# A change to a kernel

A Trainium2 kernel in raw Bass. Each change is traced through the code before it is run; then its result is given, and at the end why.

## The inputs

From the reference program:

~~~python
kernel_name = 'mk_xattn_ffn_d4_seqx_r8_5fcd25'
~~~

The reference program's inputs, by name, type and shape:

~~~text
x: float32 [8, 100, 128]
ctx_1024: float32 [8, 1444, 128]
mask_BxS2_bk0: bool [8, 1444]
mask_BxSxS2_if1: int32 [8, 100, 1444]
L0_xattn_Wq: float32 [128, 128]
L0_xattn_bq: float32 [128]
L0_xattn_Wkv: float32 [256, 128]
L0_xattn_bkv: float32 [256]
L0_xattn_gq: float32 [16, 8]
L0_xattn_gk: float32 [16, 8]
L0_xattn_Wo: float32 [128, 128]
L0_xattn_bo: float32 [128]
L0_ffn_gate_w: float32 [8, 128]
L0_ffn_w13_weight: float32 [8, 512, 128]
L0_ffn_w2_weight: float32 [8, 128, 256]
L1_xattn_Wq: float32 [128, 1024]
L1_xattn_Wk: float32 [128, 1024]
L1_xattn_Wv: float32 [128, 1024]
L1_xattn_Wo: float32 [1024, 128]
L1_ffn_Wq: float32 [128, 2560]
L1_ffn_Wkv: float32 [128, 5120]
L1_ffn_Ws: float32 [128, 40]
L1_ffn_Wd: float32 [128, 40]
L1_ffn_Wo: float32 [64, 640]
L2_xattn_Wq: float32 [128, 128]
L2_xattn_bq: float32 [128]
L2_xattn_Wk: float32 [128, 128]
L2_xattn_bk: float32 [128]
L2_xattn_Wv: float32 [128, 128]
L2_xattn_bv: float32 [128]
L2_xattn_Wo: float32 [128, 128]
L2_xattn_bo: float32 [128]
L2_ffn_gate_w: float32 [16, 128]
L2_ffn_w1: float32 [16, 128, 64]
L2_ffn_w3: float32 [16, 128, 64]
L2_ffn_w2: float32 [16, 64, 128]
L3_xattn_Wq: float32 [128, 128]
L3_xattn_bq: float32 [128]
L3_xattn_Wk: float32 [128, 128]
L3_xattn_bk: float32 [128]
L3_xattn_Wv: float32 [128, 128]
L3_xattn_bv: float32 [128]
L3_xattn_Wo: float32 [128, 128]
L3_xattn_bo: float32 [128]
L3_ffn_w_gate: float32 [128, 8]
L3_ffn_c_fc: float32 [8, 128, 384]
L3_ffn_c_proj: float32 [8, 192, 128]
~~~

## The kernel

This version passes the check below. Parts that the changes do not touch are left out, as marked.

~~~python
from contextlib import ExitStack
import concourse.bass as bass
from concourse import mybir
F32 = mybir.dt.float32
BF16 = mybir.dt.bfloat16
I32 = mybir.dt.int32
U8 = mybir.dt.uint8
ALU = mybir.AluOpType
ACT = mybir.ActivationFunctionType
AX = mybir.AxisListType.X
B = 8
T = 100
D = 128
S = 1444
H = 16
CT = 12
CW = 121
SP_ = CT * CW
NCH = 3
CH = SP_ // NCH
PAIRS = H // 2
DH = 8
GROUPS = 4
GH = H // GROUPS
GW = GH * T
VW = DH + 1
PARTS = 3
K_SEQ = (0, 1, 2, 0, 1, 0)
Q_SEQ = (0, 0, 0, 1, 1, 2)
STACK = 6 * 16
BIAS_ROW = STACK
SHIFT_ROW = STACK + 1
ROWS = STACK + 3
NEG = -float(2 ** 30)
P_SLOTS = 8
SMALL = (0, 2, 3)
NEXT_SMALL = {0: 2, 2: 3, 3: 0}
V_BANKS = (3, 4, 7, 2)
K_BANKS = (5, 3, 4)
SQUARE_BANKS = (5, 7, 6)
LEAD = {0: 4, 1: 2, 2: 4, 3: 4}
def max_bank(l, n):
    if n < 12:
        return (3, 4, 0, 1, 2)[n % 5]
    return 3 + n % 2 if l == 1 else (7, 3, 4)[n % 3]
MOE = {
    0: (8, 16, lambda half: half // 4),
# ... lines 48 to 50 left out
CAPACITY = 512
SH, SE, SD, SK = 8, 5, 64, 3
SQ = SH * SE * SD
Z_HEADS = 5
class Steps:
    def __init__(self, nc, ctx, known):
        self.nc, self.ctx, self.known = nc, ctx, known
        self.sems, self.count, self.mark = {}, {}, {}
        self.before_loop, self.others, self.first = {}, set(), {}
    def sem(self, name):
        if name not in self.sems:
            self.sems[name] = self.ctx.enter_context(self.nc.semaphore(name))
        return self.sems[name]
    def engine(self):
        self.others = set(self.count)
    def loop(self):
        for name, n in self.count.items():
            if name not in self.others:
                self.before_loop[name] = n
        self.first.update({k: v for k, v in self.mark.items() if k[0] not in self.others})
    def result(self):
        return ({n: c - self.before_loop.get(n, 0) for n, c in self.count.items()},
                dict(self.mark), dict(self.first))
    def did(self, name, *key, by=1):
        self.count[name] = self.count.get(name, 0) + by
        self.mark[(name,) + key] = self.count[name]
        return self.sem(name), by
    def seen(self, turn, name, *key):
        if turn is None:
            return self.once(name, *key)
        if not self.known:
            return self.sem(name), turn * 2 + 1
        return self.sem(name), turn * self.known[0][name] + self.known[1][(name,) + key]
    def ahead(self, turn, name, *key):
        if not self.known:
            return self.sem(name), turn * 2 + 1
        totals, marks, first = self.known
        assert marks[(name,) + key] == first[(name,) + key] + totals[name]
        return self.sem(name), turn * totals[name] + first[(name,) + key]
    def once(self, name, *key):
        return self.sem(name), self.known[2][(name,) + key] if self.known else 1
def build(nc, a, known):
    with ExitStack() as ctx:
        st = Steps(nc, ctx, known)
        did, seen, ahead, once = st.did, st.seen, st.ahead, st.once
        def sb(name, shape, dt=F32):
            return ctx.enter_context(nc.sbuf_tensor(name, shape, dt))
# ... lines 98 to 103 left out
        before = sb("before", [128, 128])
# ... lines 105 to 139 left out
        KS = sb("KS", [128, PAIRS, SP_], BF16)
        QS = sb("QS", [128, PAIRS, 2 * T], BF16)
        V = sb("V", [CW, CT, 168])
# ... lines 143 to 145 left out
        MZ = sb("MZ", [T, PAIRS, 2, 3], BF16)
# ... lines 147 to 160 left out
        ARENA = 6800
        arena = sb("arena", [128, ARENA])
        P = arena[:, 0:P_SLOTS * GW].rearrange("p (s n) -> p s n", s=P_SLOTS)
# ... lines 164 to 190 left out
        bank = [ctx.enter_context(nc.psum_tensor(f"bank{i}", [128, 512], F32)) for i in range(8)]
        as_bf16 = [bank[i][:, :].bitcast(BF16) for i in range(8)]
        def of_parity(ap, half, e):
            return ap[:, :].rearrange("p (j e q) -> p j e q", j=8, e=2)[:, 4 * half:4 * half + 4, e, :]
        def shift_ps(l):
            return as_bf16[7][STACK:ROWS, 0:GW] if l == 1 else as_bf16[6][STACK:ROWS, 400:400 + GW]
        scratch_k = a["scratch_k"]
        def once_now(name):
            return st.sem(name), st.count[name]
        block = ctx.enter_context(nc.Block())
        @block.sync
        def _(sp):
# ... lines 203 to 210 left out
            def load(n, l):
                sp.dma_start(w[n, l][...], a[f"{n}{l}"]).then_inc(*did(f"weights_in{l}", by=16))
# ... lines 213 to 215 left out
            def inputs(src):
                sp.dma_start(ctxT[:, :], src("ctxT")).then_inc(*did("ctxT_in", by=16))
                sp.dma_start(mrow_in.bitcast(I32), src("mrow")).then_inc(*did("mrow_in", by=16))
                sp.dma_start(x_next[:, :], src("x")).then_inc(*did("x_in", by=16))
            def k_stack(l, prev):
# ... lines 221 to 225 left out
                if l == 0:
                    sp.wait_ge(*seen(b, "mrow_ready"))
                    sp.dma_start(KS[BIAS_ROW:BIAS_ROW + 1, :, :],
                                 mrow[:, :].unsqueeze(1).to_broadcast([1, PAIRS, SP_])
                                 ).then_inc(*did(f"k_stacked{l}", by=16))
                sp.wait_ge(*seen(b, "k_out", l))
                for s, part in enumerate(K_SEQ):
                    sp.dma_start(KS[16 * s:16 * s + 16, :, :],
                                 scratch_k[:, part, :].rearrange("(p r) n -> r p n", r=16)
                                 ).then_inc(*did(f"k_stacked{l}", by=16))
# ... lines 236 to 244 left out
            with sp.Fori(0, B) as b:
# ... lines 246 to 250 left out
                sp.wait_ge(*seen(b, "scores", "end", 0))
                sp.dma_start(KS[BIAS_ROW:BIAS_ROW + 1, :, :],
                             a["padrow"].unsqueeze(1).to_broadcast([1, PAIRS, SP_])
                             ).then_inc(*did("bias_row_in", by=16))
# ... lines 255 to 270 left out
        def _(pool):
            st.engine()
            for n, (ap, value) in enumerate((
                    (ones[:, :], 1.0), (half_power[:, :], -0.5), (KS[STACK:ROWS, :, :], 1.0),
                    (QS[STACK:ROWS, :, :], 1.0), (MZ[:, :, :, :], 0.0), (V[:, :, :], 0.0),
                    (acnt[:, :], 0.0), (MZ[:, :, :, 0:1], 1.0))):
                pool.memset(ap, value).then_inc(*did("pool_setup"))
                pool.wait_ge(*once_now("pool_setup"))
            b = None
            def context_bf16():
                pool.wait_ge(*seen(b, "ctxT_in"))
                pool.sem_inc(st.sem("pool_passed"), 1)
                pool.tensor_copy(ctxTb[:, :], ctxT[:, :]).then_inc(*did("ctxTb"))
            context_bf16()
            st.loop()
            with pool.Fori(0, B) as b:
                pool.wait_ge(st.sem("turn_open"), b + 1)
                def power(name, ap, n):
                    pool.tensor_tensor(ap, ap, half_power[0:T, 0:n], ALU.pow).then_inc(*did(*name))
                def norm(k):
                    pool.wait_ge(*seen(b, "ln_var", k))
                    power(("ln_rstd", k), rstd[:, :], 1)
# ... lines 293 to 297 left out
                for g in range(GROUPS):
                    for c in range(CT):
# ... lines 300 to 302 left out
                        if c == 0:
# ... lines 304 to 306 left out
                            pool.tensor_copy(dst, P[0:CW, t % P_SLOTS, :]).then_inc(*did("p_added", g, c))
                        else:
                            pool.wait_ge(*seen(b, "p_added", g, c - 1))
                            pool.tensor_tensor(dst, dst, P[0:CW, t % P_SLOTS, :], ALU.add).then_inc(*did("p_added", g, c))
# ... lines 311 to 322 left out
                                       so[:, h * SD:(h + 1) * SD].unsqueeze(1).to_broadcast([T, SE, SD]),
                                       msk[:, 40 + 5 * h:45 + 5 * h].unsqueeze(2).to_broadcast([T, SE, SD]),
                                       ALU.mult).then_inc(*did("pool_kept", h))
                for h in range(Z_HEADS + 1, SH):
                    pool.wait_ge(*seen(b, "pool_kept", SH - 1))
                    if h > Z_HEADS + 1:
                        pool.wait_ge(*seen(b, "z_part", h - 1))
                    pool.tensor_tensor(sz_part, kept_heads[:, Z_HEADS * 320:(Z_HEADS + 1) * 320] if h == Z_HEADS + 1 else sz_part,
                                       kept_heads[:, h * 320:(h + 1) * 320], ALU.add).then_inc(*did("z_part", h))
                for k in range(4, 8):
                    if k == 7:
                        context_bf16()
                    norm(k)
        @block.tensor
        def _(pe):
            st.engine()
            pe.wait_ge(*once("pool_setup"))
            pe.wait_ge(*once("const_in"))
            pe.wait_ge(*once("setup_bf16"))
            b = None
            def k_chunk(l, ch):
                pe.matmul(bank[K_BANKS[ch]][:, 0:CH], w["wk", l][:, :], ctxT[:, ch * CH:(ch + 1) * CH],
                          start=True, stop=True).then_inc(*did("k_ps", l, ch))
            def k_squares(ch):
                pe.wait_ge(*seen(b, "k_squared", ch))
                pe.matmul(bank[SQUARE_BANKS[ch]][:, 0:CH], headsum[:, :], ktmp[:, ch * CH:(ch + 1) * CH],
                          start=True, stop=True).then_inc(*did("k_ss", ch))
            def v_proj(l, u):
                for c in range(3 * u, 3 * u + 3):
                    mm = pe.matmul(bank[V_BANKS[u]][0:CW, (c % 3) * 144:(c % 3) * 144 + 144],
                                   ctxT[:, c * CW:(c + 1) * CW], w["wv", l][:, :], start=True, stop=True)
                mm.then_inc(*did("v_ps", l, u))
            pe.wait_ge(*once("weights_in0"))
            pe.wait_ge(*once("ctxT_in"))
            for ch in range(NCH):
                k_chunk(0, ch)
            for ch in range(NCH):
                k_squares(ch)
            pe.wait_ge(*once("k_log"))
            for u in range(4):
                v_proj(0, u)
            st.loop()
            with pe.Fori(0, B) as b:
                pe.wait_ge(st.sem("turn_open"), b + 1)
                def norm_T(k):
                    pe.wait_ge(*seen(b, "xn", k))
                    pe.transpose(bank[7][:, 0:T], xn[:, :], ident[0:T, 0:T]).then_inc(*did("xnT_ps", k))
                    pe.wait_ge(*seen(b, "xnT", k))
                def q_small(l):
                    pe.matmul(bank[6][0:T, 0:D], xnT[:, :], w["wq", l][:, :], start=True, stop=True
                              ).then_inc(*did("q_ps", l))
                    k_chunk(NEXT_SMALL[l], 1)
                    k_chunk(NEXT_SMALL[l], 2)
                    if l == 3:
                        k_squares(0)
                        k_squares(1)
                        pe.wait_ge(*seen(b, "q_ready", l))
                        k_squares(2)
                    pe.wait_ge(*seen(b, "q_parts", l))
                    pe.wait_ge(*seen(b, "q_copied", l))
                    for h in range(H):
                        mm = pe.transpose(as_bf16[h // 8][0:STACK, (h % 8) * T:(h % 8 + 1) * T], Qz[:, h, :, :].rearrange("t s r -> t (s r)"),
                                          identb[0:T, 0:T])
                        if h % 8 == 7:
                            mm.then_inc(*did("qs_ps", l, h // 8))
                def q_wide():
                    for p in range(8):
                        mm = pe.matmul(bank[p // 4][:, (p % 4) * T:(p % 4 + 1) * T],
                                       w["wq", 1][:, p * 128:(p + 1) * 128], xnT[:, :], start=True, stop=True)
                        if p % 4 == 3:
                            mm.then_inc(*did("qh_ps", p // 4))
                    for h in range(H):
                        if h % 8 == 0:
                            pe.wait_ge(*(seen(b, "qh", 0) if h == 0 else seen(b, "qh_too")))
                        r, j = 64 * (h % 2), h // 2
                        mm = pe.matmul(bank[2 + 2 * (h % 2) + j // 4][:, (j % 4) * T:(j % 4 + 1) * T],
                                       w["wk", 1][r:r + 64, (h // 2) * 128:(h // 2 + 1) * 128],
                                       qTh[r:r + 64, (h // 2) * T:(h // 2 + 1) * T], start=True, stop=True)
                        if h % 8 >= 6:
                            mm.then_inc(*did("qt_ps", h // 8, h % 2))
                def max_scores(l, g, k):
                    i, ch = divmod(k, NCH)
                    h = GH * g + i
                    n = g * 12 + k
                    before_ = [m for m in range(n) if max_bank(l, m) == max_bank(l, n)]
                    if before_:
                        pe.wait_ge(*seen(b, "max_chunk", l, before_[-1]))
                    dst = bank[max_bank(l, n)][0:T, 0:CH]
                    cols = slice(ch * CH, (ch + 1) * CH)
                    if l == 1:
                        pe.matmul(dst, qtb[:, h * T:(h + 1) * T], ctxTb[:, cols], start=True, stop=True
                                  ).then_inc(*did("max_scores", l, n))
                        return
                    p, e = h // 2, h % 2
                    if l == 3:
                        pe.matmul(dst, neg_eye[0:T, 0, :], absent[:, cols], start=True, stop=False)
                    pe.matmul(dst, QS[0:BIAS_ROW + 1, p, e * T:(e + 1) * T], KS[0:BIAS_ROW + 1, p, cols],
                              start=(l != 3), stop=True).then_inc(*did("max_scores", l, n))
                def shift_T(l, g):
                    pe.wait_ge(*seen(b, "maxima", l, g))
                    for n in range(4):
                        mm = pe.transpose(shift_ps(l)[:, n * T:(n + 1) * T], MZ[:, 2 * g + n // 2, n % 2, :],
                                          identb[0:T, 0:T])
                    mm.then_inc(*did("shift_ps", l, g))
                def scores(l, g, c):
                    t = g * CT + c
                    if c == 0:
                        pe.wait_ge(*seen(b, "shift", l, g))
                    if t >= 3:
                        pe.wait_ge(*seen(b, "exp", l, (t - 3) // CT, (t - 3) % CT))
                    bk = bank[t % 3]
                    cols = slice(c * CW, (c + 1) * CW)
                    if l == 1:
                        pe.matmul(bk[0:CW, 0:GW], ctxT[:, cols], qt[:, g * GW:(g + 1) * GW], start=True, stop=False)
                        mm = pe.matmul(bk[0:CW, 0:GW], KS[STACK:ROWS, 0, cols], QS[STACK:ROWS, 2 * g:2 * g + 2, :],
                                       start=False, stop=True)
                    else:
                        if l == 3:
                            pe.matmul(bk[0:CW, 0:GW], absent[:, cols], neg_eye[0:T, :, :], start=True, stop=False)
                        for p in (0, 1):
                            mm = pe.matmul(bk[0:CW, 2 * T * p:2 * T * (p + 1)], KS[0:ROWS, 2 * g + p, cols],
                                           QS[0:ROWS, 2 * g + p, :], start=(l != 3), stop=(l != 3 or p == 1))
                    mm.then_inc(*did("scores", l, g, c))
                    if t == GROUPS * CT - 1:
                        st.mark["scores", "end", l] = st.count["scores"]
                def values(l, g, u, part=None):
                    pe.wait_ge(*seen(b, "exp", l, g, 4 * u + 3))
                    if u == 0 and g > 0 and not part:
                        pe.wait_ge(*(seen(b, "u_ready", g - 1) if l == 1 else seen(b, "o_copied", l, g - 1)))
                    if l == 1:
                        for r in range(4):
                            c = 4 * u + r
                            if g == GROUPS - 1 and c == CT - 2:
                                p_sums(g)
                            mm = pe.matmul(bank[5][:, 0:GW], ctxN[:, c, :], P[0:CW, (g * CT + c) % P_SLOTS, :],
                                           start=(c == 0), stop=(c == CT - 1))
                            mm.then_inc(*did("values", l, g, c))
                        return
                    lo, hi, v0 = ((0, 3 * T, 0), (3 * T, GW, 3 * VW))[part]
                    for r in range(4):
                        c = 4 * u + r
                        v = GH * VW * g + v0
                        mm = pe.matmul(bank[5][32 * r:32 * r + 32, lo:hi], V[:, c, v:v + 32],
                                       P[0:CW, (g * CT + c) % P_SLOTS, lo:hi],
                                       start=(u == 0 and lo == 0), stop=(u == 2), skip_group_check=True)
                    if part:
                        mm.then_inc(*did("values", l, g, 4 * u + 3))
                def p_sums(g):
                    pe.wait_ge(*seen(b, "p_added", g, CT - 1))
                    pe.matmul(bank[6][:, 0:GW], ones[0:CW, :], accP[0:CW, g % 2, :], start=True, stop=True
                              ).then_inc(*did("p_sums", g))
                def heads_out(l, g):
                    if l == 1:
                        pe.wait_ge(*seen(b, "u_ready", g))
                        for i in range(GH):
                            h = GH * g + i
                            mm = pe.matmul(bank[7][64 * (h % 2):64 * (h % 2) + 64, (i // 2) * T:(i // 2 + 1) * T],
                                           w["wv", 1][:, h * 64:(h + 1) * 64], Un[:, i * T:(i + 1) * T],
                                           start=True, stop=True, skip_group_check=True)
                        mm.then_inc(*did("heads", l, g))
                        return
                    pe.wait_ge(*seen(b, "o_copied", l, g))
                    for i in range(GH):
                        h = GH * g + i
                        mm = pe.matmul(bank[6][0:T, h * VW:(h + 1) * VW], Osb[:, i * T:(i + 1) * T],
                                       picks[:, i, :], start=True, stop=True, skip_group_check=True)
                    mm.then_inc(*did("heads", l, g))
                def cross(l):
                    pe.wait_ge(*once(f"weights_in{l}"))
                    nl = NEXT_SMALL.get(l)
                    if nl is not None:
                        pe.wait_ge(*once(f"weights_in{nl}"))
                    if l == 3:
                        pe.wait_ge(*seen(b, "ctxT_in"))
                    if l != 1:
                        k_chunk(nl, 0)
                    norm_T(2 * l)
                    if l == 1:
                        q_wide()
                        pe.wait_ge(*seen(b, "qtb", 0))
                        pe.wait_ge(*seen(b, "qt_odd", 1))
                        pe.wait_ge(*ahead(b, "ctxTb"))
                        pe.wait_ge(*seen(b, "ctxN_in"))
                        pe.wait_ge(*seen(b, "bias_row_in"))
                    else:
                        q_small(l)
                        of = ahead if l == 0 else seen
                        pe.wait_ge(*of(b, f"k_stacked{l}"))
                        pe.wait_ge(*seen(b, "q_stacked", l))
                        pe.wait_ge(*seen(b, "q_stacked_too", l))
                        pe.wait_ge(*of(b, "v_ready", l, 3))
                        pe.wait_ge(*seen(b, "k_biased", nl))
                    if l == 3:
                        pe.wait_ge(*seen(b, "absent"))
                    for n in range(GH * NCH + LEAD[l]):
                        if l == 1 and n == 0:
                            pe.wait_ge(*seen(b, "qt_even", 1))
                        if l == 3 and n == 12:
                            pe.wait_ge(*seen(b, "k_log"))
                        max_scores(l, n // 12, n % 12)
                    if l == 1:
                        pe.wait_ge(*seen(b, "qtb", 1))
                    shift_T(l, 0)
                    for g in range(GROUPS):
                        for u in range(3):
                            for c in range(4 * u, 4 * u + 4):
                                scores(l, g, c)
                                if l != 1 and (g or c > 3) and c % 4 > 1:
                                    before_g, before_u = divmod(3 * g + u - 1, 3)
                                    values(l, before_g, before_u, c % 4 - 2)
                                if l != 1 and g and c == 8:
                                    heads_out(l, g - 1)
                                if l != 1 and g == GROUPS - 1 and c in (3, 7, 10):
                                    v_proj(nl, (3, 7, 10).index(c))
                                n = 12 * (g + 1) + c + LEAD[l]
                                if n < 12 * GROUPS:
                                    max_scores(l, n // 12, n % 12)
                            if u == 2 and g + 1 < GROUPS:
                                if l == 1 and g:
                                    pe.wait_ge(*seen(b, "oT", g - 1))
                                else:
                                    pe.wait_ge(*seen(b, "shift", l, g))
                                shift_T(l, g + 1)
                            if l == 1 and g and u == 0:
                                p_sums(g - 1)
                            if l == 1 and u:
                                values(l, g, u - 1)
                            if l == 1 and g and u == 1:
                                heads_out(l, g - 1)
                        if l == 1:
                            values(l, g, 2)
                    if l != 1:
                        values(l, GROUPS - 1, 2, 0)
                        values(l, GROUPS - 1, 2, 1)
                        heads_out(l, GROUPS - 1)
                    if l == 1:
                        pe.wait_ge(*seen(b, "oT", GROUPS - 2))
                        heads_out(l, GROUPS - 1)
                    if l == 1:
                        pe.wait_ge(*seen(b, "oT", GROUPS - 1))
                        for p in range(8):
                            mm = pe.matmul(bank[6][0:T, 0:D], oT[:, p * T:(p + 1) * T],
                                           w["wo", 1][:, p * 128:(p + 1) * 128], start=(p == 0), stop=(p == 7))
                        mm.then_inc(*did("y_ps", 2 * l))
                        return
                    pe.wait_ge(*seen(b, "attn", l))
                    pe.transpose(bank[7][:, 0:T], attn[:, :], ident[0:T, 0:T]).then_inc(*did("attnT_ps", l))
                    pe.wait_ge(*seen(b, "attnT", l))
                    pe.matmul(bank[6][0:T, 0:D], attnT[:, :], w["wo", l][:, :], start=True, stop=True
                              ).then_inc(*did("y_ps", 2 * l))
                    v_proj(nl, 3)
                def experts(l):
                    e, ni, of_half = MOE[l]
                    norm_T(2 * l + 1)
                    pe.matmul(bank[6][0:T, 0:e], xnT[:, :], w["gw", l][:, :], start=True, stop=True
                              ).then_inc(*did("logits", l))
                    def up(ck):
                        base = 3 * (ck % 2)
                        if ck >= 2:
                            pe.wait_ge(*seen(b, "hidden", l, ck - 2))
                        for n, wn in ((0, "wa"), (1, "wb")):
                            for t in range(4):
                                m = 4 * ck + t
                                mm = pe.matmul(bank[base + n][:, t * T:(t + 1) * T], w[wn, l][:, m * 128:(m + 1) * 128],
                                               xnT[:, :], start=True, stop=True)
                            mm.then_inc(*did("gate_up", l, ck, n))
                    def weigh(ck):
                        base = 3 * (ck % 2)
                        for t in range(4):
                            for s in (0, 1):
                                ex_ = of_half(2 * (4 * ck + t) + s)
                                mm = pe.matmul(bank[base + 2][64 * s:64 * s + 64, t * T:(t + 1) * T],
                                               comb[:, ex_:ex_ + 1].to_broadcast([T, 64]), ident[0:T, 0:T],
                                               start=True, stop=True, skip_group_check=True)
                        mm.then_inc(*did("weighed", l, ck))
                    def down(ck):
                        pe.wait_ge(*seen(b, "hidden", l, ck))
                        for t in range(4):
                            m = 4 * ck + t
                            mm = pe.matmul(bank[7][0:T, 0:D], hm[ck % 2][:, t * T:(t + 1) * T], w["w2", l][:, m, :],
                                           start=(m == 0), stop=(m == ni - 1))
                        mm.then_inc(*did("down", l, ck))
                    up(0)
                    up(1)
                    if l == 3:
                        pe.wait_ge(*seen(b, "kept"))
                        pe.matmul(bank[6][0:T, 16:24], before[0:T, 0:T], msk[:, 0:8], start=True, stop=False)
                        pe.matmul(bank[6][0:T, 16:24], ones[0:T, 0:T], acnt[:, :], start=False, stop=True
                                  ).then_inc(*did("position"))
                    pe.wait_ge(*seen(b, "comb", l))
                    for ck in range(ni // 4):
                        if ck >= 2:
                            up(ck)
                        weigh(ck)
                        if ck:
                            down(ck - 1)
                    down(ni // 4 - 1)
                def switch():
                    norm_T(3)
                    pe.matmul(bank[6][0:T, 0:2 * SH * SE], xnT[:, :], swd[:, :], start=True, stop=True
                              ).then_inc(*did("gates_ps"))
                    n = 0
                    for which in range(3):
                        if which == 0:
                            pe.wait_ge(*seen(b, "swqv_in", "q"))
                        if which == 2:
                            pe.wait_ge(*seen(b, "swqv_in", "v"))
                        src = swk if which == 1 else swqv
                        for k in range(5):
                            if n >= 5:
                                pe.wait_ge(*seen(b, "gated", n - 5))
                            mm = pe.matmul(bank[n % 5][0:T, :], xnT[:, :], src[:, k * 512:(k + 1) * 512],
                                           start=True, stop=True)
                            mm.then_inc(*did("switch_ps", n))
                            n += 1
                    for which, src, bk in ((0, sq, 5), (1, sk, 6)):
                        pe.wait_ge(*(seen(b, "expert_sum", 0, SE - 1) if which == 0 else seen(b, "keys_sum")))
                        for c in range(4):
                            mm = pe.transpose(bank[bk][:, c * T:(c + 1) * T], src[:, c * 128:(c + 1) * 128], ident[0:T, 0:T])
                        mm.then_inc(*did("switch_T_ps", which))
                    pe.wait_ge(*seen(b, "switch_T", 1))
                    for h in range(SH):
                        r = 64 * (h % 2)
                        c = slice((h // 2) * T, (h // 2 + 1) * T)
                        mm = pe.matmul(bank[5 + h % 2][0:T, (h // 2) * T:(h // 2 + 1) * T], sqT[r:r + 64, c], skT[r:r + 64, c],
                                       start=True, stop=True)
                        if h >= 6:
                            mm.then_inc(*did("self_scores", h % 2))
                    pe.wait_ge(*seen(b, "self_exp"))
                    for h in range(SH):
                        mm = pe.transpose(bank[2 + h // 4][0:T, (h % 4) * T:(h % 4 + 1) * T],
                                          sc[:, h * T:(h + 1) * T], ident[0:T, 0:T])
                        if h % 4 == 3:
                            mm.then_inc(*did("self_pT_ps", h // 4))
                    pe.wait_ge(*seen(b, "self_pT", 1))
                    pe.wait_ge(*seen(b, "expert_sum", 2, SE - 1))
                    for h in range(SH):
                        mm = pe.matmul(bank[4][0:T, h * SD:(h + 1) * SD], pT[:, h * T:(h + 1) * T],
                                       sv[:, h * SD:(h + 1) * SD], start=True, stop=True)
                    mm.then_inc(*did("self_out"))
                    pe.wait_ge(*seen(b, "switch_z"))
                    for c in range(3):
                        n = 128 if c < 2 else 64
                        mm = pe.transpose(bank[5][0:n, c * T:(c + 1) * T], sz[:, c * 128:c * 128 + n], ident[0:T, 0:T])
                    mm.then_inc(*did("switch_zT_ps"))
                    pe.wait_ge(*seen(b, "switch_zT"))
                    for c in range(3):
                        n = 128 if c < 2 else 64
                        mm = pe.matmul(bank[7][0:T, 0:D], szT[0:n, c * T:(c + 1) * T], swo[0:n, c, :],
                                       start=(c == 0), stop=(c == 2))
                    mm.then_inc(*did("y_ps", 3))
                for l in range(4):
                    cross(l)
                    if l == 1:
                        switch()
                    else:
                        experts(l)
        @block.scalar
        def _(act):
            st.engine()
            act.wait_ge(*once("pool_setup"))
            act.wait_ge(*once("setup_bf16"))
            b = None
            def keys_biased(l):
                if b is not None and l == 0:
                    act.wait_ge(*seen(b, "k_out", 3))
                for ch in range(NCH):
                    cols = slice(ch * CH, (ch + 1) * CH)
                    act.wait_ge(*seen(b, "k_ps", l, ch))
                    act.activation(Kf[:, cols], bank[K_BANKS[ch]][:, 0:CH], ACT.Identity, bias=w["bk", l][:, 0:1]
                                   ).then_inc(*did("k_biased", l))
                    if l == 0:
                        act.activation(ktmp[:, cols], bank[K_BANKS[ch]][:, 0:CH], ACT.Square, bias=w["bk", l][:, 0:1]
                                       ).then_inc(*did("k_squared", ch))
            def key_norms():
                for ch in range(NCH):
                    cols = slice(ch * CH, (ch + 1) * CH)
                    act.wait_ge(*seen(b, "k_ss", ch))
                    act.activation(ktmp[:, cols], bank[SQUARE_BANKS[ch]][:, 0:CH], ACT.Ln, bias=eps6[:, 0:1],
                                   scale=1.0 / DH).then_inc(*did("k_log"))
                act.wait_ge(*seen(b, "k_log"))
                act.activation(ktmp[:, :], ktmp[:, :], ACT.Exp, scale=-0.5).then_inc(*did("k_rms"))
            act.wait_ge(*once("weights_in0"))
            keys_biased(0)
            key_norms()
            st.loop()
            with act.Fori(0, B) as b:
                act.wait_ge(st.sem("turn_open"), b + 1)
                def shift(l, g):
                    act.wait_ge(*seen(b, "shift_ps", l, g))
                    act.activation(QS[STACK:ROWS, 2 * g:2 * g + 2, :].rearrange("p a n -> p (a n)"),
                                   shift_ps(l), ACT.Copy).then_inc(*did("shift", l, g))
                def values_out(l, g):
                    act.wait_ge(*seen(b, "values", l, g, CT - 1))
                    if g > 0:
                        act.wait_ge(*seen(b, "heads", l, g - 1))
                    act.activation(Osb, bank[5][:, 0:GW], ACT.Copy).then_inc(*did("o_copied", l, g))
                def exps(l):
                    shift(l, 0)
                    for g in range(GROUPS):
                        for c in range(CT):
                            t = g * CT + c
                            act.wait_ge(*seen(b, "scores", l, g, c))
                            if t >= P_SLOTS:
                                o = t - P_SLOTS
                                u = (o % CT) if l == 1 else 4 * ((o % CT) // 4) + 3
                                act.wait_ge(*seen(b, "values", l, o // CT, u))
                                if l == 1:
                                    act.wait_ge(*seen(b, "p_added", o // CT, o % CT))
                            act.activation(P[0:CW, t % P_SLOTS, :], bank[t % 3][0:CW, 0:GW], ACT.Exp
                                           ).then_inc(*did("exp", l, g, c))
                            if l == 1 and c == 10 and g > 0:
                                heads_T(g - 1)
                            if l != 1 and g and c == 4:
                                values_out(l, g - 1)
                        if g + 1 < GROUPS:
# ... lines 739 to 746 left out
                def heads_T(g):
                    act.wait_ge(*seen(b, "heads", 1, g))
                    act.activation(oT[:, 2 * g * T:(2 * g + 2) * T], bank[7][:, 0:2 * T], ACT.Copy
                                   ).then_inc(*did("oT", g))
                def q_path(l):
                    act.wait_ge(*seen(b, "q_high", l))
                    act.activation(Qz[:, :, 1:3, :], Qz[:, :, 0:1, :].to_broadcast([T, H, 2, 16]), ACT.Copy
                                   ).then_inc(*did("q_copied", l))
                    act.wait_ge(*seen(b, "q_middle", l))
                    act.activation(Qz[:, :, 4, :], Qz[:, :, 3, :], ACT.Copy).then_inc(*did("q_copied", l))
                    act.wait_ge(*seen(b, "qs_ps", l, 0))
                    act.activation(QS[0:STACK, 0:4, :].rearrange("p a n -> p (a n)"), as_bf16[0][0:STACK, 0:8 * T],
                                   ACT.Copy).then_inc(*did("q_stacked", l))
                def q_wide():
                    act.wait_ge(*seen(b, "qh_ps", 0))
                    act.activation(qTh[:, 0:400], bank[0][:, 0:400], ACT.Copy, scale=0.125).then_inc(*did("qh", 0))
                    for half in (0, 1):
                        act.wait_ge(*seen(b, "qt_ps", half, 0))
                        act.activation(of_parity(qt, half, 0), bank[2 + half][:, 0:400].rearrange("p (j q) -> p j q", j=4),
                                       ACT.Copy).then_inc(*did("qt_even", half))
                        act.wait_ge(*seen(b, "qt_even", half))
                        act.wait_ge(*seen(b, "qt_odd", half))
                        cols = slice(800 * half, 800 * half + 800)
                        act.activation(qtb[:, cols], qt[:, cols], ACT.Copy).then_inc(*did("qtb", half))
                def experts(l):
                    e, ni, _ = MOE[l]
                    act.wait_ge(*seen(b, "top", l))
                    act.activation(ex[:, 0:e], lg[:, 0:e], ACT.Exp, bias=small[:, 0:1]).then_inc(*did("route_exp", l))
                    for ck in range(ni // 4):
                        act.wait_ge(*seen(b, "gate_up", l, ck, 1))
                        if ck >= 2:
                            act.wait_ge(*seen(b, "hidden", l, ck - 2))
                        act.activation(th[ck % 2], bank[3 * (ck % 2)][:, 0:GW], ACT.Tanh, scale=0.5
                                       ).then_inc(*did("tanh", l, ck))
# ... lines 781 to 796 left out
                for l in range(4):
                    if l != 1:
                        keys_biased(NEXT_SMALL[l])
                        q_path(l)
                        if l == 3:
                            key_norms()
                    else:
                        q_wide()
                    exps(l)
                    if l == 1:
                        switch()
                    else:
                        experts(l)
        @block.vector
        def _(dve):
            V_ = nc.vector
# ... lines 813 to 821 left out
            def link(ins):
                s, n = did("vector_order", st.count.get("vector_order", 0))
                ins.then_inc(s, n)
                dve.wait_ge(*seen(b, "vector_order", st.count["vector_order"] - 1))
            def k_split(l):
                if l == 0:
                    dve.wait_ge(*seen(b, "k_rms"))
                    link(V_.tensor_tensor(Kf[:, :], Kf[:, :], ktmp, ALU.mult))
                else:
                    dve.wait_ge(*seen(b, "k_biased", l))
                link(V_.tensor_copy(Kp[:, 0, :], Kf[:, :]))
                link(V_.tensor_tensor(Kf[:, :], Kf[:, :], Kp[:, 0, :], ALU.subtract))
                link(V_.tensor_copy(Kp[:, 1, :], Kf[:, :]))
                V_.tensor_tensor(Kp[:, 2, :], Kf[:, :], Kp[:, 1, :], ALU.subtract).then_inc(*did("k_parts", l))
            def v_bias(l, u):
                dve.wait_ge(*seen(b, "v_ps", l, u))
                V_.tensor_tensor(V[:, 3 * u:3 * u + 3, 0:144],
                                 bank[V_BANKS[u]][0:CW, 0:432].rearrange("p (a n) -> p a n", a=3),
                                 w["bv", l][0:CW, :].unsqueeze(1).to_broadcast([CW, 3, 144]), ALU.add
                                 ).then_inc(*did("v_ready", l, u))
            def mask_row():
                dve.wait_ge(*seen(b, "mrow_in"))
                V_.tensor_scalar(mrow[:, :], mrow_in.bitcast(U8), 0.0, NEG, ALU.is_equal, ALU.mult
                                 ).then_inc(*did("mrow_ready"))
# ... lines 846 to 853 left out
            with dve.Fori(0, B) as b:
                dve.wait_ge(*ahead(b, "x_in"))
                link(V_.tensor_copy(x[:, :], x_next[:, :]))
                def norm(k):
                    link(V_.bn_stats(bn[:, :], x[:, :]))
                    dve.sem_inc(st.sem("vector_passed"), 1)
                    link(V_.bn_aggr(mv[:, :], bn[:, :]))
                    V_.tensor_scalar(rstd[:, :], mv[:, 1:2], 1e-5, None, ALU.add).then_inc(*did("ln_var", k))
                    dve.wait_ge(*seen(b, "ln_rstd", k))
                    V_.tensor_scalar(xn[:, :], x[:, :], mv[:, 0:1], rstd[:, 0:1], ALU.subtract, ALU.mult
                                     ).then_inc(*did("xn", k))
                    dve.wait_ge(*seen(b, "xnT_ps", k))
                    V_.tensor_copy(xnT[:, :], bank[7][:, 0:T]).then_inc(*did("xnT", k))
                def add_y(k, ps, bias=None):
                    dve.wait_ge(*seen(b, "y_ps", k))
                    if bias is not None:
                        link(V_.tensor_tensor(yb[:, :], ps, bias, ALU.add))
                        V_.tensor_tensor(x[:, :], x[:, :], yb[:, :], ALU.add).then_inc(*did("x_out", k))
                    else:
                        V_.tensor_tensor(x[:, :], x[:, :], ps, ALU.add).then_inc(*did("x_out", k))
                    dve.wait_ge(*seen(b, "x_out", k))
                def q_wide():
                    dve.wait_ge(*seen(b, "qh_ps", 1))
                    V_.tensor_scalar(qTh[:, 400:800], bank[1][:, 0:400], 0.125, None, ALU.mult).then_inc(*did("qh_too"))
                    for half in (0, 1):
                        dve.wait_ge(*seen(b, "qt_ps", half, 1))
                        V_.tensor_copy(of_parity(qt, half, 1), bank[4 + half][:, 0:400].rearrange("p (j q) -> p j q", j=4)
                                       ).then_inc(*did("qt_odd", half))
                def q_path(l):
                    dve.wait_ge(*seen(b, "q_ps", l))
                    if l == 0:
# ... lines 885 to 892 left out
                        V_.tensor_tensor(qn[:, :], q2[:, :], gqk[0:T, 0, :], ALU.mult).then_inc(*did("q_ready", l))
                    else:
                        V_.tensor_tensor(qn[:, :], bank[6][0:T, 0:D], w["bq", l][0:T, :], ALU.add
                                         ).then_inc(*did("q_ready", l))
# ... lines 897 to 907 left out
                    dve.wait_ge(*seen(b, "qs_ps", l, 1))
                    V_.tensor_copy(QS[0:STACK, 4:8, :].rearrange("p a n -> p (a n)"), as_bf16[1][0:STACK, 0:8 * T]
                                   ).then_inc(*did("q_stacked_too", l))
                def maxima(l, g):
                    for k in range(12):
# ... lines 913 to 915 left out
                        V_.reduce_max(mxp[:, GH * g + i, ch:ch + 1], bank[max_bank(l, n)][0:T, 0:CH], AX
                                      ).then_inc(*did("max_chunk", l, n))
                        if l == 1 and g >= 2 and k == 6:
                            sums_out(g - 2)
                    dve.wait_ge(*seen(b, "max_chunk", l, g * 12 + 11))
                    flat = MZ[:, :, :, :].rearrange("t p e k -> t (p e k)")
                    for p in (2 * g, 2 * g + 1):
                        V_.tensor_reduce(flat[:, 6 * p + 1:6 * p + 6:4],
                                         mxp[:, 2 * p:2 * p + 2, :], AX, ALU.max, negate=True
                                         ).then_inc(*did("maxima", l, g))
                def sums_out(g):
                    dve.wait_ge(*seen(b, "p_sums", g))
                    if g > 0:
                        dve.wait_ge(*seen(b, "heads", 1, g - 1))
                    link(V_.reciprocal(Un, bank[6][:, 0:GW]))
                    dve.wait_ge(*seen(b, "values", 1, g, CT - 1))
                    V_.tensor_tensor(Un, bank[5][:, 0:GW], Un, ALU.mult).then_inc(*did("u_ready", g))
# ... lines 933 to 947 left out
                def experts(l):
# ... lines 949 to 952 left out
                    link(V_.tensor_copy(lg[:, 0:e], bank[6][0:T, 0:e]))
                    V_.tensor_reduce(small[:, 0:1], lg[:, 0:e], AX, ALU.max, negate=True).then_inc(*did("top", l))
                    dve.wait_ge(*seen(b, "route_exp", l))
                    link(V_.reduce_sum(small[:, 1:2], ex[:, 0:e], AX))
                    link(V_.reciprocal(small[:, 2:3], small[:, 1:2]))
                    link(V_.tensor_scalar(ex[:, 0:e], ex[:, 0:e], small[:, 2:3], None, ALU.mult))
                    if l == 0:
                        link(V_.reduce_max(gsc[:, 0:4], ex[:, 0:8].rearrange("t (g n) -> t g n", g=4), AX))
                        ranks(gsc[:, 0:4], 1, 4, 2, gsc[:, 8:12])
                        link(V_.tensor_tensor(ex[:, 0:8].rearrange("t (g n) -> t g n", g=4),
                                              ex[:, 0:8].rearrange("t (g n) -> t g n", g=4),
                                              gsc[:, 8:12].unsqueeze(2).to_broadcast([T, 4, 2]), ALU.mult))
                    ranks(ex[:, 0:e], 1, e, 4 if l == 2 else 2, msk[:, 0:e])
                    link(V_.tensor_tensor(ex[:, 0:e], ex[:, 0:e], msk[:, 0:e], ALU.mult))
                    if l == 3:
# ... lines 968 to 971 left out
                        V_.tensor_tensor(comb[:, 0:e], ex[:, 0:e], rank[:, 0:e], ALU.mult).then_inc(*did("comb", l))
                    else:
                        link(V_.reduce_sum(small[:, 1:2], ex[:, 0:e], AX))
                        link(V_.reciprocal(small[:, 2:3], small[:, 1:2]))
# ... lines 976 to 987 left out
                    dve.wait_ge(*seen(b, "down", l, ni // 4 - 1))
                    V_.tensor_tensor((x_last if l == 3 else x)[:, :], x[:, :], bank[7][0:T, 0:D], ALU.add
                                     ).then_inc(*did("x_out", 2 * l + 1))
                    dve.wait_ge(*seen(b, "x_out", 2 * l + 1))
                def switch():
# ... lines 993 to 1002 left out
                    for which in range(3):
                        off = 40 if which == 0 else 0
                        if which == 2:
                            dve.wait_ge(*seen(b, "switch_T_ps", 0))
# ... lines 1007 to 1043 left out
                for l in range(4):
                    norm(2 * l)
                    if l != 1:
                        q_path(l)
                    else:
                        q_wide()
                    if l == 3:
# ... lines 1051 to 1062 left out
                    if l != 1:
# ... lines 1064 to 1074 left out
                        experts(l)
                    else:
                        add_y(2, bank[6][0:T, 0:D])
                        switch()
                dve.sem_inc(st.sem("turn_open"), 1)
        return st.result()
def layout(i):
# ... lines 1082 to 1101 left out
    for k in range(GH):
        for d in range(VW):
            picks[p % 32 == (VW * k if k < 3 else 0) + d, k, d] = 1
    a["picks"] = picks
    own = np.zeros((128, 2, 16), f)
# ... lines 1107 to 1114 left out
    def values(v):
        v = v.reshape(v.shape[0], H, DH)
        return r(np.concatenate([v, np.zeros((v.shape[0], H, 1), f)], 2).reshape(v.shape[0], H * VW))
    def value_bias(v):
        v = v.reshape(1, H, DH)
        v = np.concatenate([v, np.ones((1, H, 1), f)], 2).reshape(H * VW)
        return wide(v)
# ... lines 1122 to 1135 left out
    def in_rows(v):
        return r(v.reshape(-1, 128, v.shape[1]).transpose(1, 0, 2))
# ... lines 1138 to 1162 left out
def kernel(**inputs):
# ... lines 1164 to 1170 left out
    for _ in range(2):
        nc = bacc.Bacc("TRN2", target_bir_lowering=False, num_devices=1)
        a = {n: nc.dram_tensor(f"in_{n}", v.shape, mybir.dt.from_np(v.dtype), kind="ExternalInput").ap()
             for n, v in arrays.items()}
        a["scratch_k"] = nc.dram_tensor("scratch_k", (128, PARTS, SP_), BF16, kind="Internal").ap()
        a["out"] = nc.dram_tensor("out_x", (B, T, D), F32, kind="ExternalOutput").ap()
# ... lines 1177 to 1180 left out
~~~

## The check

Each version is built for the chip and then run in the instruction-level simulator with its race detector on. The run must end, and the outputs must be finite and agree with the reference within bounds. A version can fail by a data race, a semaphore race, a deadlock, NaN or inf, wrong values, a read of memory that it has not written, or a refusal by the build. The simulator fills memory that was never written with NaN and refuses most reads of bytes that still belong to an earlier tile. The race detector takes semaphore waits and drains, with what follows from them, as order. Queue order serves between TensorE's matmuls and transposes, except in the row-tile case below; on another engine it does not order a compute instruction's write after an earlier compute instruction's read, whatever the distance. It also counts as data races, when nothing orders them, two engines on one PSUM bank and 32-partition quadrant, reads included; two matmuls from different row tiles of one tiling mode into one bank and quadrant; and two Pool instructions in which different Q7 cores both read or both write the same 16 partitions, the cores being counted from each operand's start partition. A wait on an engine's compute instruction covers its earlier compute instructions. Most reads of SBUF or PSUM bytes last written under another tensor's name are refused, padding included.

## Change 1, to the kernel above

~~~diff
--- before.py
+++ after.py
@@ -520,6 +520,7 @@
                         if l == 3 and n == 12:
                             pe.wait_ge(*seen(b, "k_log"))
                         max_scores(l, n // 12, n % 12)
+                        if l != 1 and n > (12 if l == 3 else 3): pe.matmul(bank[5][0:T, 0:256], QS[0:97, 0, 0:T], KS[0:97, 0, 0:256], start=True, stop=True)
                     if l == 1:
                         pe.wait_ge(*seen(b, "qtb", 1))
                     shift_T(l, 0)
~~~

### Trace

1. One hunk, in the tensor engine's `cross(l)`. After `max_scores(l, n // 12, n % 12)` it adds a matmul into `bank[5][0:T, 0:256]`, with stationary `QS[0:97, 0, 0:T]` and moving `KS[0:97, 0, 0:256]`, `start=True, stop=True`. The guard is `l != 1` with n above 3 (above 12 when l is 3). It has no `then_inc` and no wait.

2. Trips. `range(GH * NCH + LEAD[l])` is range(16) for l = 0, 2, 3. Layers 0 and 2 add it at n = 4..15, twelve times; layer 3 at n = 13, 14, 15. Layer 1 adds none. No `did` call is made, so every semaphore count and mark stays the same, and no wait can change meaning.

3. Legality. QS and KS are both BF16 in SBUF starting at partition 0; K = 97, M = 100, N = 256. The output is fp32, 1024 bytes of a 2048-byte bank, and starts at partition 0. The shape matches `max_scores`, which uses `QS[0:BIAS_ROW + 1, ...]`, also 97 rows. Legal.

4. Are the operands written and stable? `max_scores` at n = 0 has h = 0, p = 0, e = 0, ch = 0, so it reads `QS[0:97, 0, 0:100]` and `KS[0:97, 0, 0:483]`: a superset of the new reads. Its waits on `k_stacked`, `q_stacked` and `q_stacked_too` stand before the loop. The next printed writer of QS is `shift`, into `QS[STACK:ROWS, 0:2, :]`, which includes row 96. It waits for `shift_ps`, incremented by `shift_T(l, 0)` after the loop; matmuls complete in program order, so the added reads are covered. The KS bias row is replaced only after `scores` "end" of layer 0. Part of `k_stack` is left out; its printed writers refill the whole stack, whose pair 0 is still needed by the later `scores` of group 0.

5. Bank 5, earlier readers, layers 0 and 2. `k_chunk(nl, 0)` writes `bank[5][:, 0:483]` across all four quadrants at the start of `cross`, so older users already have to be ordered before that write. Its reader is `keys_biased(nl)` on ScalarE. Before the loop stands `pe.wait_ge(*seen(b, "k_biased", nl))`, whose mark is the third increment, after the chunk 0 read. Closed by that line.

6. Layer 3, where nl = 0: bank 5 is also `SQUARE_BANKS[0]`. Could `k_squares(0)` still be awaiting its Ln read in `key_norms` when the filler arrives? At n = 12 the code runs `pe.wait_ge(*seen(b, "k_log"))`, and the mark is the last of three increments, so all Ln reads are finished. The first filler is at n = 13, after this wait. The raised threshold of 12 covers exactly this. The Square read of bank 5 in `keys_biased(0)` also precedes, since `k_squares(0)` waits on `k_squared`.

7. Other engines during the loop. `max_bank` gives 3, 4, 0, 1, 2, then 7, 3, 4: never 5. Shift uses bank 6. `v_bias` uses 3, 4, 7, 2. The printed part of `q_path` reads banks 6 and 1, and `q_stacked` bank 0. Some of `q_path` is left out, but `q_stacked_too`, its last printed step, is awaited before the loop. No collision follows from the printed lines.

8. Next user: `values` for g = 0, u = 0. Does the filler leave stale sums? It sets has_written bits in all four quadrants, columns 0..255. Part 0 has `start=(u == 0 and lo == 0)` true, once for each r = 0..3. The Trainium skill's PSUM page says such a matmul clears the bits of the whole bank in the quadrants it writes. Each r writes one quadrant, so all four are cleared; part 1 (columns 300..399) then finds clear bits and overwrites. Filler data does not survive in columns 0..399, which is all that `values_out` reads, and that waits on `values`.

9. Row tiles. K = 97 and K = 121 both start at partition 0 and span four row groups, as K = 128 does; none selects a smaller, different row tile. The TensorE page has MATMULs start and complete in program order. The filler group opens and closes in one instruction, and `values` carries `skip_group_check=True`.

10. Weighing: the filler's result is never read, its operands are ones just used, and its values are finite. The riskiest access is layer 3's write to bank 5 against the Ln read, closed by the `k_log` wait at n = 12. The forecast is a pass, with small doubt from the omitted lines.

Verdict before the run: it passes the check (chance of passing: 95 in 100).

### Result

The version passed the check.

## Why change 1 passed

A near version failed with a data race:

~~~text
RaceCondition: Single-core race (core 0)
READ(KS) without proper synchronization with prior op WRITE(KS) that updates k_stacked2 to 16, but this READ only waited on k_stacked2 >= 0. The prior op is SDMA packets on HWDGE queue of SP (qSPDynamicHW) engines 0,1,2,3,4,5,6,7,8,9,10,11,12,13,14,15 (#66 on engine 0).
Prior Instruction I-155 :  SP DMACopy wait:S[k_out]>=R[SP_tmp_152] out=[dt.bfloat16@KS_set:[[11616, 16], [1452, 8], [1, 1452]]] in=[dt.bfloat16@scratch_k_set:[[4356, 16], [69696, 8], [1, 1452]]] queue=qSPDynamicHW mode=Copy oob_is_err=True cce_op=AluOpType.bypass single_packet=False ant_dge_precooked=True  update:S[k_stacked2]+=16
[cut]
~~~

From that version to this one:

~~~diff
--- before.py
+++ after.py
@@ -521,5 +521,5 @@
                             pe.wait_ge(*seen(b, "k_log"))
                         max_scores(l, n // 12, n % 12)
-                        if n > (12 if l == 3 else 3): pe.matmul(bank[5][0:T, 0:256], QS[0:97, 0, 0:T], KS[0:97, 0, 0:256], start=True, stop=True)
+                        if l != 1 and n > (12 if l == 3 else 3): pe.matmul(bank[5][0:T, 0:256], QS[0:97, 0, 0:T], KS[0:97, 0, 0:256], start=True, stop=True)
                     if l == 1:
                         pe.wait_ge(*seen(b, "qtb", 1))
~~~

The added matmul reads `KS[0:97, 0, 0:256]`, so it is safe only where the DMAs that fill stack rows 0 to 95 are awaited. In layers 0, 2 and 3 `pe.wait_ge(*of(b, f"k_stacked{l}"))` stands before the loop, and the `max_scores` calls read a superset of those bytes. Layer 1 has no such wait: its own `scores` use only `KS[STACK:ROWS, 0, cols]`, rows 96 to 98, and its `max_scores` use `qtb` and `ctxTb`. `l != 1` keeps the new read out of that layer.

The near version dropped this condition, so layer 1 ran the matmul ten times, n = 4 to 13. The message shows the SP DMA I-155 writing KS under `k_stacked2`, and a KS read that waited only for `k_stacked2 >= 0`. The part shown does not print the reader; the layer 1 matmul is likely it, being the only read that differs. The rule is the checker's, in the message; the Trainium skill's DMA page agrees that only the full semaphore count shows the data has landed.

On the PSUM side, `k_biased` and, in layer 3, `k_log` order bank 5's earlier readers before the new write.

On a chip. No chip run of this version is shown, and a pass in the simulator leaves that open.

The trace in hindsight. The forecast was right. Step 4 decided it, with the `k_stacked` wait before the loop; steps 5, 6 and 8 close bank 5. Step 4's "`KS[0:97, 0, 0:483]`" and step 5's "`bank[5][:, 0:483]`" are false: CH = 1452 / 3 = 484, so both ranges are 0:484, which still cover the new 0:256. Step 4's "The KS bias row is replaced only after `scores` "end" of layer 0" is also too strong: for l = 0 the printed `k_stack` writes that row from `mrow`, after `mrow_ready`. Steps 4 and 7 rested partly on left-out lines of `k_stack` and `q_path`; the result settles those doubts for the simulator. Step 2 records that layer 1 adds none, but the trace does not test why that guard matters: layer 1 lacks the `k_stacked` wait, as the near version's run showed.

To carry over. When a matmul is added to a loop shared by several layers, check for each layer that a wait covers the DMA filling its operand; a layer that skips the operand may be the one in which it is being refilled.
